# A change to a kernel

A Trainium2 kernel in raw Bass. Each change is traced through the code before it is run; then its result is given, and at the end why.

## The inputs

From the reference program:

~~~python
kernel_name = 'mk_adaln_d1_jaxref_r8_e6a3db'
~~~

The reference program's inputs, by name, type and shape:

~~~text
L0_attn_u: float32 [8, 512, 256]
L0_attn_in_proj_w: float32 [1156, 256]
L0_attn_in_proj_b: float32 [1156]
L0_attn_conv_w: float32 [640, 1, 4]
L0_attn_conv_b: float32 [640]
L0_attn_dt_bias: float32 [4]
L0_attn_A_log: float32 [4]
L0_attn_ln_w: float32 [512]
L0_attn_ln_b: float32 [512]
L0_attn_out_proj_w: float32 [256, 512]
L0_attn_out_proj_b: float32 [256]
L0_ffn_router_w: float32 [8, 256]
L0_ffn_w_gate_up: float32 [8, 256, 1024]
L0_ffn_w_down: float32 [8, 512, 256]
L0_ffn_shared_gate_up: float32 [256, 1024]
L0_ffn_shared_down: float32 [512, 256]
L0_c: float32 [8, 256]
L0_wmod: float32 [256, 1536]
~~~

## The kernel

This version passes the check below. Parts that the changes do not touch are left out, as marked.

~~~python
from contextlib import ExitStack
import concourse.bass as bass
from concourse import mybir
F32 = mybir.dt.float32
I32 = mybir.dt.int32
ALU = mybir.AluOpType
ACT = mybir.ActivationFunctionType
AX = mybir.AxisListType
P = 128
NB, SEQ, D = 8, 512, 256
NC = SEQ // P
H, HD, NS = 4, 128, 64
DI = H * HD
NT = 5
NPROJ = 2 * DI + 2 * NS + H
E, F = 8, 512
KD, KF, KI = D // P, F // P, DI // P
WE = KD * 2 * F + KF * D
# ... lines 19 to 34 left out
C_CMP = C_P + 1
C_I = C_CMP + TOK // P
C_OFF = C_I + NBLK * E
# ... lines 38 to 44 stand in the diff
        self.i, self.par = i, par
    def next(self):
        return Batch(self.i, 1) if self.par == 0 else Batch(self.i + 1, 0)
    def plus(self, k):
        return self if k == 0 else self.next().plus(k - 1)
    def num(self, add=0):
        return self.i * 2 + (self.par + add)
class Count:
    def __init__(self, sem, per, step=1):
        self.sem, self.per, self.step = sem, per, step
    def at(self, b, k):
        return b.i * (2 * self.per * self.step) + (self.per * b.par + k + 2 * self.per) * self.step
    def start(self, eng, batches=2):
        eng.sem_inc(self.sem, batches * self.per * self.step)
class Slot:
    def __init__(self, ap, full, free, uses):
        self.ap, self.uses = ap, uses
        self.full, self.free = Count(full, len(uses)), Count(free, len(uses))
    def index(self, use, mode):
        if mode == "pro":
            return [u for u in self.uses if u[0] == "A"].index(use)
        if mode == "last":
            return [u for u in self.uses if u[0] != "A"].index(use)
        return self.uses.index(use)
class Turn:
    def __init__(self, b, mode):
        self.b, self.mode = b, mode
        self.n = None if mode == "last" else b.next()
class Chain:
    def __init__(self, eng, count):
        self.eng, self.count, self.k, self.b = eng, count, 0, None
    def begin(self, b):
        self.b, self.k = b, 0
    def link(self, ins, apart=None):
# ... lines 79 to 85 left out
def build(nc, u, w_in, w_out, w_router, w_mod, c_t, w_experts, w_shared, cols_in, rows_in, consts_in, out):
    ctx = ExitStack()
    with ctx:
# ... lines 89 to 94 left out
        We = sb("We", [P, E * WE])
# ... lines 96 to 102 left out
        Wsg = Ws[:, 0:KD * 2 * F].rearrange("p (k n) -> p k n", k=KD)
        Wsd = Ws[:, KD * 2 * F:].rearrange("p (k n) -> p k n", k=KF)
        Xt = [early(NC * DI).rearrange("p (c n) -> p c n", c=NC) for _ in range(2)]
        Zs = [early(NC * DI).rearrange("p (c n) -> p c n", c=NC) for _ in range(2)]
        Win = early(KD * NPROJ).rearrange("p (k n) -> p k n", k=KD)
        xpre = [early(3 + SEQ) for _ in range(2)]
        Wout = sb("Wout", [P, KI, D])
        Wr = sb("Wr", [P, KD, E])
        Wmod = We[:, 0:KD * 6 * D].rearrange("p (k n) -> p k n", k=KD)
# ... lines 112 to 115 left out
        cT = sb("cT", [P, KD, NB])
        cTs = sb("cTs", [P, KD, NB])
        cth = sb("cth", [P, KD, NB])
# ... lines 119 to 121 left out
        negA = sb("negA", [P, H])
        dtb = sb("dtb", [P, H])
# ... lines 124 to 127 left out
        hT = sb("hT", [P, KD, SEQ])
# ... lines 129 to 132 left out
        CT = [early(SEQ) for _ in range(2)]
        Btok = [sb(f"Btok{q}", [P, NC, NS]) for q in range(2)]
        zh = [early(DI) for _ in range(2)]
        zth = [early(DI) for _ in range(2)]
        dts = sb("dts", [P, 8, NC * H])
        dt = [sb(f"dt{q}", [P, NC, H]) for q in range(2)]
        da = [sb(f"da{q}", [P, NC, H]) for q in range(2)]
        arhs = [early(H * P).rearrange("p (h l) -> p h l", h=H) for _ in range(NC)]
        Ex = [early(H * P).rearrange("p (h l) -> p h l", h=H) for _ in range(2)]
        ec = [sb(f"ec{c}", [P, 3 * H]) for c in range(NC)]
        Gm = early(P)
        Wm = early(H * P).rearrange("p (h l) -> p h l", h=H)
        Bh = early(H * NS).rearrange("p (h n) -> p h n", h=H)
        St = sb("St", [NS, H, HD])
# ... lines 147 to 151 left out
        mvy = [sb(f"mvy{q}", [P, 3]) for q in range(2)]
        mvx = [sb(f"mvx{q}", [P, 3]) for q in range(2)]
        power = sb("power", [P, NC])
        vl1 = sb("vl1", [P, NC])
        rs = [sb(f"ry{q}", [P, 2]) for q in range(2)]
        rs2 = [sb(f"rx{q}", [P, 2]) for q in range(2)]
# ... lines 158 to 162 left out
        h2T = sb("h2T", [P, KD, SEQ])
# ... lines 164 to 166 left out
        rt = sb("rt", [P, 4, NC, E])
# ... lines 168 to 178 left out
        mpre = h2T[0:NB, :, :].rearrange("b k n -> b (k n)")
# ... lines 180 to 186 left out
        bxT = [h2T[:, :, q * P:(q + 1) * P] for q in range(2)]
# ... lines 188 to 195 left out
        banks = {n: pb("ps" + n) for n in ("T0", "T1", "W0", "W1", "SG", "YD", "YO", "M")}
# ... lines 197 to 200 left out
        SG = slot("SG", banks["SG"][:, :], ["seg0"] + [f"{w}{c + k}" for c in range(NC - 1) for k, w in ((1, "seg"), (0, "dS"))])
        YD = slot("YD", banks["YD"][:, :], [f"yd{c}" for c in range(NC)] + ["Cg1", "Cg3"])
        YO = slot("YO", banks["YO"][:, :], ["g0", "g1"] + [f"{w}{c + k}" for c in range(1, NC - 1) for k, w in ((1, "g"), (0, "yo"))] + [f"yo{NC - 1}", "Cu1", "Cu3"])
        M = banks["M"]
        MM = slot("M", M[:, :], ["Adt", "op0", "op1", "op2", "op3", "rt", "rk"])
        SLOTS = [*T, *W, SG, YD, YO, MM]
        WHERE = {use: s for s in SLOTS for use in s.uses}
        def count(name, per, step=1):
            return Count(sem(name), per, step)
# ... lines 210 to 213 left out
        hT_ready = count("hT_ready", KD)
# ... lines 215 to 221 left out
        ec_ready = count("ec_ready", NC)
# ... lines 223 to 225 left out
        h2T_ready = count("h2T_ready", NC)
# ... lines 227 to 234 left out
        conv_ready = count("conv_ready", NT)
        xs_ready = count("xs_ready", NT)
# ... lines 237 to 243 stand in the diff
        modb_ready = count("modb_ready", 1)
        gab_ready = count("gab_ready", 1)
        ln1_stats = count("ln1_stats", 1)
        onehot_ready = count("onehot_ready", 1)
        gate_ready = count("gate_ready", 1)
        pos_ready = count("pos_ready", 1)
# ... lines 250 to 255 stand in the diff
        x1_stats = count("x1_stats", NC)
        ln1_power = count("ln1_power", 1)
        hn_ready = count("hn_ready", NC)
        arhs_ready = count("arhs_ready", NC)
        Bh_ready = count("Bh_ready", NC - 1)
        xg_ready = count("xg_ready", 1)
        h2_scaled = count("h2_scaled", NC)
        h2_ready = count("h2_ready", NC)
        h2g_ready = count("h2g_ready", NC)
        BY_ACT = [hT_ready, xpre_ready, tap_ready, th_ready, zth_ready, dte_ready, btok_ready, E_ready,
                  ec_ready, yn_ready, yT_ready, n2_ready, h2T_ready, gth_ready, gbrow_ready, fth_ready]
# ... lines 267 to 273 stand in the diff
        cth_done, cs_done, modmm_done, mod_set, mod_stored = (sem(n) for n in (
            "cth_done", "cs_done", "modmm_done", "mod_set", "mod_stored"))
# ... lines 276 to 279 left out
        scan_over, power_set, passed = sem("scan_over"), sem("power_set"), sem("passed")
        FIRST = Batch(0, 0)
        BEFORE = Batch(-1, 1)
        def opened(pe, t, use):
            s = WHERE[use]
            pe.wait_ge(s.free.sem, s.free.at(t.b, s.index(use, t.mode)))
            return s.ap
        def filled(eng, t, use):
            s = WHERE[use]
            eng.wait_ge(s.full.sem, s.full.at(t.b, s.index(use, t.mode) + 1))
            return s.ap
        def rows_left(eng, b):
            eng.wait_ge(scattered, b.i * (2 * 16 * NC) + 16 * (NC * b.par + 1))
        def emptied(eng, t, use):
            s = WHERE[use]
            eng.wait_ge(s.free.sem, s.free.at(t.b, s.index(use, t.mode) + 1))
        def fill(use, ins):
            ins.then_inc(WHERE[use].full.sem, 1)
        def empty(use, ins):
            ins.then_inc(WHERE[use].free.sem, 1)
        def wait(eng, count, b, k):
            eng.wait_ge(count.sem, count.at(b, k))
        def apart(eng):
            eng.sem_inc(passed, 1)
        def turns(eng, body):
# ... lines 305 to 308 left out
            body(Turn(Batch(NB // 2 - 1, 1), "last"), False)
# ... lines 310 to 347 left out
        def routed_tensor(pe):
# ... lines 349 to 351 left out
            def turn_block(b):
                landed(pe, bx_loaded, b)
                wait(pe, bxT_ready, b, -1)
                for k in range(KD):
                    ins = pe.transpose(banks[f"T{b.par}"][:, k * P:(k + 1) * P], bx[b.par][:, k * P:(k + 1) * P], ident)
                ins.then_inc(bturned.sem, 1)
            def gate_up(b):
                at = table(pe, 1, b, (E - 1) * WE)
                wait(pe, bxT_ready, b, 1)
                for ps, done, used_up, first in ((Gb[b.par], gfull, bhg_ready, 0), (Ub[b.par], ufull, bhid_ready, F)):
                    wait(pe, used_up, b, -1)
                    for k in range(KD):
                        ins = pe.matmul(ps[:, :], bxT[b.par][:, k, :], We[:, bass.ds(at + (2 * F * k + first), F)],
                                        start=(k == 0), stop=(k == KD - 1))
                    ins.then_inc(done.sem, 1)
            def turn_hidden(b):
                wait(pe, bhid_ready, b, 1)
                wait(pe, bhT_ready, b, 0)
                for k in range(KF):
                    ins = pe.transpose(banks["SG"][:, k * P:(k + 1) * P], bhid[b.par][:, k * P:(k + 1) * P], ident)
                ins.then_inc(hturned.sem, 1)
            def down(b):
# ... lines 374 to 376 left out
                for k in range(KF):
                    ins = pe.matmul(M[:, 0:D], bhT[b.par][:, k, :],
                                    We[:, bass.ds(at + (KD * 2 * F + D * k), D)], start=(k == 0), stop=(k == KF - 1))
# ... lines 380 to 393 left out
        def routed_scalar(act):
            for cnt in (bxT_ready, bth_ready, bhT_ready):
                cnt.start(act)
            def evac_block(b):
                wait(act, bturned, b, 1)
                act.activation(bxT[b.par], banks[f"T{b.par}"][:, 0:KD * P].rearrange("p (k n) -> p k n", k=KD), ACT.Copy)\
# ... lines 400 to 404 left out
            def evac_hidden(b):
                wait(act, hturned, b, 1)
                act.activation(bhT[b.par], banks["SG"][:, :].rearrange("p (k n) -> p k n", k=KF), ACT.Copy).then_inc(bhT_ready.sem, 1)
# ... lines 408 to 417 left out
        def routed_vector(dve):
# ... lines 419 to 428 left out
            link(dve.tensor_tensor(tabj[:, :, :], tab[:, 0, :].unsqueeze(2).broadcast_to([P, E, TOK // P]),
# ... lines 430 to 457 left out
            def combine(b):
                q = b.par
                wait(dve, dfull, b, 1)
                landed(dve, rest_loaded, b)
                dve.scalar_tensor_tensor(out=bt[q], in0=M[:, 0:D], scalar=0.5, in1=brest[q][:, D:2 * D],
                                         op0=ALU.mult, op1=ALU.mult).then_inc(bt_ready.sem, 1)
                wait(dve, bt_ready, b, 1)
                dve.tensor_tensor(bo[q], bt[q], brest[q][:, 0:D], ALU.add).then_inc(bo_ready.sem, 1)
            hidden(Batch(0, 0))
            def body(b, ahead):
                if ahead >= 1:
                    hidden(b.plus(1))
                combine(b)
# ... lines 471 to 500 left out
        def _(sp):
# ... lines 502 to 507 left out
            sp.dma_start(Wr[:, :, :], w_router).then_inc(consts_in_sb, 16)
# ... lines 509 to 519 left out
            def move_ct(n):
                wait(sp, xs_ready, n, 1)
                sp.dma_start(CT[n.par][0:NS, :], BCs[n.par][NS:2 * NS, :]).then_inc(ct_moved.sem, 16)
# ... lines 523 to 540 left out
            sp.wait_ge(scan_over, 1)
# ... lines 542 to 544 left out
        def _(pe):
            for s in SLOTS:
                s.full.start(pe, 1)
                s.free.start(pe, 1)
            def project_hT(t):
                wait(pe, hn_ready, t.n, NC)
                for k in range(KD):
                    ps = opened(pe, t, f"AhT{k}")
                    for c in range(NC):
                        ins = pe.transpose(ps[:, c * P:(c + 1) * P], hn[:, c, k * P:(k + 1) * P], ident)
                    fill(f"AhT{k}", ins)
            def project_dt(t):
                wait(pe, hT_ready, t.n, KD)
                ps = opened(pe, t, "Adt")
                for c in range(NC):
                    for k in range(KD):
                        ins = pe.matmul(ps[:, c * H:(c + 1) * H], hT[:, k, c * P:(c + 1) * P],
                                        Win[:, k, NPROJ - H:NPROJ], start=(k == 0), stop=(k == KD - 1))
                fill("Adt", ins)
            def project_x(t, name, first):
                ps = opened(pe, t, name)
                for k in range(KD):
                    ins = pe.matmul(ps, Win[:, k, first:first + P], hT[:, k, :], start=(k == 0), stop=(k == KD - 1))
                fill(name, ins)
            def project_z(t, c):
                ps = opened(pe, t, f"Az{c}")
                for k in range(KD):
                    ins = pe.matmul(ps, hT[:, k, c * P:(c + 1) * P], Win[:, k, 0:DI], start=(k == 0), stop=(k == KD - 1))
                fill(f"Az{c}", ins)
            def turn_B(t):
                wait(pe, xs_ready, t.n, 1)
                ps = opened(pe, t, "AtB")
                apart(pe)
                for c in range(NC):
                    ins = pe.transpose(ps[:, c * NS:(c + 1) * NS], BCs[t.n.par][0:NS, c * P:(c + 1) * P], ident[0:NS, 0:NS])
                fill("AtB", ins)
            def turn_x(t, j):
                wait(pe, xs_ready, t.n, j + 2)
                ps = opened(pe, t, f"AtX{j}")
                for c in range(NC):
                    ins = pe.transpose(ps[:, c * P:(c + 1) * P], xs[j % 2][:, c * P:(c + 1) * P], ident)
                fill(f"AtX{j}", ins)
            def piece(t, k):
                if not t.n:
                    return
                if k == 0:
                    project_hT(t)
                elif k == 1:
                    project_dt(t)
# ... lines 594 to 601 stand in the diff
                    turn_x(t, k - 5)
            def scan_1(t, c):
                b = t.b
# ... lines 605 to 608 left out
                ps = opened(pe, t, f"g{c}")
                fill(f"g{c}", pe.matmul(ps[:, 0:P], BCs[q][0:NS, cs], CT[q][0:NS, cs], start=True, stop=True))
                wait(pe, arhs_ready, b, c + 1)
                ps = opened(pe, t, f"seg{c}")
                fill(f"seg{c}", pe.matmul(ps, GT, arhs[c][:, :, :].rearrange("p h l -> p (h l)"), start=True, stop=True))
                ps = opened(pe, t, f"cu{c}")
                for k, m in enumerate((LE, GT, ONE)):
                    ins = pe.matmul(ps[:, k * H:(k + 1) * H], m, da[q][:, c, :], start=True, stop=True)
                fill(f"cu{c}", ins)
            def scan_2(t, c):
# ... lines 619 to 634 stand in the diff
                    for h in range(H):
                        ins = pe.matmul(ps[0:NS, h * HD:(h + 1) * HD], Bh[:, h, :], Xt[q][:, c, h * HD:(h + 1) * HD], start=True, stop=True)
                    fill(f"dS{c}", ins)
            def turn_y(t, c):
                wait(pe, yn_ready, t.b, c + 1)
                ps = opened(pe, t, f"yT{c}")
                for k in range(KI):
                    ins = pe.transpose(ps[:, k * P:(k + 1) * P], yn[c % 2][:, k * P:(k + 1) * P], ident)
                fill(f"yT{c}", ins)
            def project_y(t, c):
                wait(pe, yT_ready, t.b, c + 1)
                ps = opened(pe, t, f"op{c}")
                for k in range(KI):
                    ins = pe.matmul(ps[:, 0:D], yT[:, k, :], Wout[:, k, :], start=(k == 0), stop=(k == KI - 1))
                fill(f"op{c}", ins)
            def turn_h2(t, c):
                wait(pe, h2_ready, t.b, c + 1)
                ps = opened(pe, t, f"h2T{c}")
                for k in range(KD):
                    ins = pe.transpose(ps[:, k * P:(k + 1) * P], h2[:, c, k * P:(k + 1) * P], ident)
                fill(f"h2T{c}", ins)
            def gate_up(t, j):
                for name, first in ((f"Cg{j}", j * P), (f"Cu{j}", F + j * P)):
                    ps = opened(pe, t, name)
# ... lines 659 to 672 stand in the diff
                ps = opened(pe, t, "rk")
                oh = onehot[:, :, :].rearrange("p c e -> p (c e)")
                pe.matmul(ps[:, 0:NC * E], LT, oh, start=True, stop=True)
                fill("rk", pe.matmul(ps[:, NC * E:2 * NC * E], ONE, oh, start=True, stop=True))
# ... lines 677 to 679 left out
                for c in range(NC):
                    ps = opened(pe, t, f"dn{c}")
                    for j in range(KF):
                        ins = pe.matmul(ps[:, 0:D], hid[:, j, c * P:(c + 1) * P], Wsd[:, j, :], start=(j == 0), stop=(j == KF - 1))
# ... lines 684 to 706 stand in the diff
            for j, n in enumerate(("W0", "W1")):
                for k in range(KD):
                    ins = pe.matmul(banks[n][0:NB, :], cTs[:, k, :], Wmod[:, k, (j + 1) * 512:(j + 2) * 512], start=(k == 0), stop=(k == KD - 1))
            for j in range(4):
                for k in range(KD):
                    ins = pe.matmul(M[:, j * NB:(j + 1) * NB], Wmod[:, k, j * P:(j + 1) * P], cTs[:, k, :], start=(k == 0), stop=(k == KD - 1))
# ... lines 713 to 716 left out
                ins = pe.matmul(banks["YD"][:, 0:D], lnb_b[:, k, :], Wout[:, k, :], start=(k == 0), stop=(k == KI - 1))
            ins.then_inc(bmm_done, 1)
# ... lines 719 to 725 stand in the diff
                if rest and rest < len(s.uses):
                    pe.wait_ge(s.free.sem, s.free.at(BEFORE, len(s.uses) - rest))
                if rest:
                    pe.sem_inc(s.full.sem, rest)
                    pe.sem_inc(s.free.sem, rest)
# ... lines 731 to 734 left out
        def _(act):
            for cnt in BY_ACT:
                cnt.start(act)
            def evac_hT(t):
                wait(act, modb_ready, t.n, 1)
                for k in range(KD):
                    ps = filled(act, t, f"AhT{k}")
                    ins = act.activation(hT[:, k, :], ps, ACT.Identity, bias=modb[:, k:k + 1], scale=modb[:, 2 + k:3 + k])
                    empty(f"AhT{k}", ins)
                for k in range(KD):
                    emptied(act, t, f"AhT{k}")
                    act.sem_inc(hT_ready.sem, 1)
            def evac_x(t, q):
# ... lines 748 to 750 left out
                ps = filled(act, t, name)
# ... lines 752 to 754 left out
                act.sem_inc(WHERE[name].free.sem, 1)
# ... lines 756 to 765 left out
            def piece(t, k):
                if not t.n:
                    return
                n = t.n
                if k == 0:
                    evac_hT(t)
                if k == 1:
                    evac_x(t, 0)
                if k == 2:
                    wait(act, dtx_ready, n, 1)
                    act.activation(dts[:, 2, :], dts[:, 1, :], ACT.Exp, scale=-1.0).then_inc(dte_ready.sem, 1)
                    evac_x(t, 1)
                if 3 <= k <= 5:
                    if k == 5:
                        ps = filled(act, t, "AtB")
                        empty("AtB", act.activation(Btok[n.par][:, :, :].rearrange("p c n -> p (c n)"), ps[:, 0:NC * NS], ACT.Copy))
                        emptied(act, t, "AtB")
                        act.sem_inc(btok_ready.sem, 1)
                    tanh_x(t, k - 3)
                    evac_x(t, k - 1)
                if k == 6:
                    tanh_x(t, 3)
                if k == 7:
                    tanh_x(t, 4)
                    tanh_z(t, 0)
                if k == 8:
# ... lines 792 to 797 stand in the diff
                ps = filled(act, t, f"seg{c}")
                wait(act, W_ready, b, c - 1)
                act.activation(Ex[c % 2][:, :, :].rearrange("p h l -> p (h l)"), ps, ACT.Exp).then_inc(E_ready.sem, 1)
                ps = filled(act, t, f"cu{c}")
                act.activation(ec[c][:, :], ps[:, 0:3 * H], ACT.Exp).then_inc(ec_ready.sem, 1)
                wait(act, E_ready, b, c + 1)
                wait(act, ec_ready, b, c + 1)
                act.sem_inc(SG.free.sem, 1)
                act.sem_inc(WHERE[f"cu{c}"].free.sem, 1)
            def norm_y(t, c):
                wait(act, y_stats, t.b, c + 1)
                act.activation(yn[c % 2][:, :], y[c % 2][:, :], ACT.Identity, bias=rs[c % 2][:, 1:2], scale=rs[c % 2][:, 0:1]).then_inc(yn_ready.sem, 1)
            def evac_yT(t, c):
                ps = filled(act, t, f"yT{c}")
                act.activation(yT[:, :, :].rearrange("p k n -> p (k n)"), ps, ACT.Copy).then_inc(yT_ready.sem, 1)
                wait(act, yT_ready, t.b, c + 1)
                act.sem_inc(WHERE[f"yT{c}"].free.sem, 1)
            def norm_x1(t, c):
                wait(act, x1_stats, t.b, c + 1)
                wait(act, h2_ready, t.b, c - 1)
                act.activation(n2[c % 2][:, :], rowbuf[:, c, D:2 * D], ACT.Identity, bias=rs2[c % 2][:, 1:2], scale=rs2[c % 2][:, 0:1]).then_inc(n2_ready.sem, 1)
            def evac_h2T(t, c):
                ps = filled(act, t, f"h2T{c}")
                act.activation(h2T[:, :, c * P:(c + 1) * P], ps[:, 0:KD * P].rearrange("p (k n) -> p k n", k=KD), ACT.Copy).then_inc(h2T_ready.sem, 1)
                wait(act, h2T_ready, t.b, c + 1)
                act.sem_inc(WHERE[f"h2T{c}"].free.sem, 1)
# ... lines 824 to 845 stand in the diff
                act.wait_ge(mod_loaded[b.par], b.i * 16 + 16)
                for c in range(NC):
                    ins = act.activation(rowbuf[:, c, 2 * D:3 * D], mrow[b.par][:, 3, :], ACT.Copy)
                ins.then_inc(gbrow_ready.sem, 1)
                for j in range(KF):
                    ps = filled(act, t, f"Cg{j}")
                    wait(act, hid_ready, b, j - 1)
                    act.activation(th[j % 2][:, :], ps, ACT.Tanh, scale=0.5).then_inc(fth_ready.sem, 1)
            act.wait_ge(consts_in_sb, 96)
            act.activation(cth[:, :, :], cT[:, :, :], ACT.Tanh, scale=0.5).then_inc(cth_done, 1)
# ... lines 856 to 862 stand in the diff
        @block.vector
        def _(dve):
# ... lines 865 to 867 left out
            def ln1(b, count):
                cl.begin(b)
                dve.wait_ge(x_loaded[b.par], b.i * 16 + 16)
                wait(dve, hn_ready, b, 0)
# ... lines 872 to 879 left out
            def dt_1(t):
                n = t.n
                ps = filled(dve, t, "Adt")
                v = dts[:, 0, :].rearrange("p (c h) -> p c h", c=NC)
                empty("Adt", dve.tensor_tensor(v, ps[:, 0:NC * H].rearrange("p (c h) -> p c h", c=NC),
                                               dtb[:, :].unsqueeze(1).broadcast_to([P, NC, H]), ALU.add))
# ... lines 886 to 888 left out
            def dt_2(t):
# ... lines 890 to 903 left out
                dve.tensor_tensor(da[n.par][:, :, :], dt[n.par][:, :, :], negA[:, :].unsqueeze(1).broadcast_to([P, NC, H]),
# ... lines 905 to 915 left out
            def finish_x(t, q):
# ... lines 917 to 920 left out
                else:
                    o = xs[(q - 1) % 2][:, :]
                    if q >= 3:
                        filled(dve, t, f"AtX{q - 3}")
                dve.scalar_tensor_tensor(out=o, in0=th[q % 2][:, :], scalar=1.0, in1=acc[q % 2][:, :],
                                         op0=ALU.add, op1=ALU.mult).then_inc(xs_ready.sem, 1)
            def evac_X(t, j):
                n = t.n
                ps = filled(dve, t, f"AtX{j}")
                wait(dve, dt_ready, n, 1)
                dve.tensor_tensor(Xt[n.par][:, :, j * P:(j + 1) * P], ps.rearrange("p (c d) -> p c d", c=NC),
                                  dt[n.par][:, :, j:j + 1].broadcast_to([P, NC, P]), ALU.mult).then_inc(X_ready.sem, 1)
                wait(dve, X_ready, n, j + 1)
                dve.sem_inc(WHERE[f"AtX{j}"].free.sem, 1)
            def half_z(t, c):
                n = t.n
                ps = filled(dve, t, f"Az{c}")
# ... lines 938 to 941 left out
                dve.sem_inc(WHERE[f"Az{c}"].free.sem, 1)
# ... lines 943 to 947 left out
            def piece(t, k):
                if not t.n:
                    return
                if k == 0:
                    ca.begin(t.n)
                    wait(dve, hT_ready, t.n, 0)
                    dve.tensor_copy(modb[:, :], modc[:, :, bass.ds(t.n.num(), 1)].rearrange("p m a -> p (m a)")).then_inc(modb_ready.sem, 1)
                if k == 1:
                    dt_1(t)
                if k == 2:
                    conv(t, 0)
                    dt_2(t)
                if k == 3:
                    finish_x(t, 0)
                    conv(t, 1)
                if k == 4:
                    finish_x(t, 1)
                    conv(t, 2)
                if k == 5:
                    finish_x(t, 2)
                    conv(t, 3)
                if k == 6:
                    evac_X(t, 0)
                    finish_x(t, 3)
                    conv(t, 4)
                if k == 7:
                    evac_X(t, 1)
                    half_z(t, 0)
                    finish_x(t, 4)
                if k == 8:
# ... lines 978 to 987 stand in the diff
                    ca.end()
            def mask_g(t, c):
                ps = filled(dve, t, f"g{c}")
# ... lines 991 to 993 left out
            def mask_w(t, c):
                b = t.b
                wait(dve, E_ready, b, c + 1)
                dve.tensor_tensor(Wm[:, :, :], Ex[c % 2][:, :, :], Gm[:, :].unsqueeze(1).broadcast_to([P, H, P]), ALU.mult)\
                    .then_inc(W_ready.sem, 1)
            def combine(t, c):
                b = t.b
                q = c % 2
                yd = filled(dve, t, f"yd{c}")
                wait(dve, z_ready, b, c + 1)
                wait(dve, yn_ready, b, c - 1)
                if c > 0:
                    yo = filled(dve, t, f"yo{c}")
                    wait(dve, ec_ready, b, c + 1)
                    dve.tensor_tensor(y[q][:, :].rearrange("p (h d) -> p h d", h=H), yo.rearrange("p (h d) -> p h d", h=H),
                                      ec[c][:, 0:H].unsqueeze(2).broadcast_to([P, H, HD]), ALU.mult).then_inc(YO.free.sem, 1)
                    emptied(dve, t, f"yo{c}")
                    dve.tensor_tensor(y[q][:, :], y[q][:, :], yd, ALU.add).then_inc(YD.free.sem, 1)
                    emptied(dve, t, f"yd{c}")
                    cb_.link(dve.tensor_tensor(y[q][:, :], y[q][:, :], Zs[b.par][:, c, :], ALU.mult))
# ... lines 1014 to 1033 stand in the diff
                x1 = rowbuf[:, c, D:2 * D]
                if c == 0:
                    wait(dve, xg_ready, b, 1)
                    rows_left(dve, b)
                ps = filled(dve, t, f"op{c}")
                empty(f"op{c}", dve.tensor_tensor(t1[:, :], ps[:, 0:D], mrow[b.par][:, 0, :], ALU.mult))
                emptied(dve, t, f"op{c}")
                dve.tensor_tensor(x1, t1[:, :], xin[b.par][:, c, :], ALU.add).then_inc(x1_ready.sem, 1)
                wait(dve, x1_ready, b, c + 1)
                wait(dve, n2_ready, b, c - 1)
                cb_.link(dve.bn_stats(st[:, :], x1), apart)
                cb_.link(dve.bn_aggr(mvx[q][:, 0:2], st[:, :]))
                dve.tensor_scalar(mvx[q][:, 2:3], mvx[q][:, 1:2], EPS, None, ALU.add).then_inc(x1_var.sem, 1)
            def route(t):
                b = t.b
                ps = filled(dve, t, "rt")
                empty("rt", dve.tensor_copy(lg[:, :, :].rearrange("p c e -> p (c e)"), ps[:, 0:NC * E]))
                emptied(dve, t, "rt")
                cb_.link(dve.tensor_reduce(mx[:, 0, :], lg[:, :, :], AX.X, ALU.max))
                cb_.link(dve.tensor_tensor(rt[:, 0], lg[:, :, :], mx[:, 0, :].unsqueeze(2).broadcast_to([P, NC, E]), ALU.is_equal))
                cb_.link(dve.tensor_tensor(rt[:, 1], rt[:, 0], K[:, C_TIE:C_TIE + E].unsqueeze(1).broadcast_to([P, NC, E]), ALU.mult))
                cb_.link(dve.tensor_reduce(mx[:, 2, :], rt[:, 1], AX.X, ALU.max))
                dve.tensor_tensor(onehot[:, :, :], rt[:, 1], mx[:, 2, :].unsqueeze(2).broadcast_to([P, NC, E]), ALU.is_equal)\
                    .then_inc(onehot_ready.sem, 1)
            def place(t):
# ... lines 1059 to 1061 left out
                ps = filled(dve, t, "rk")
                for c in range(NC):
                    cb_.link(dve.tensor_tensor(carry[:, c + 1, :], carry[:, c, :], ps[:, (NC + c) * E:(NC + c + 1) * E], ALU.add))
                empty("rk", dve.tensor_tensor(rt[:, 2], carry[:, 0:NC, :],
# ... lines 1066 to 1068 left out
                cb_.link(dve.tensor_tensor(rt[:, 3], rt[:, 2], onehot[:, :, :], ALU.mult))
                cb_.link(dve.tensor_reduce(posf[:, :], rt[:, 3], AX.X, ALU.add))
# ... lines 1071 to 1074 left out
            def hidden(t, j):
                b = t.b
                wait(dve, fth_ready, b, j + 1)
                g, up = WHERE[f"Cg{j}"], WHERE[f"Cu{j}"]
# ... lines 1079 to 1081 left out
                filled(dve, t, f"Cu{j}")
                dve.tensor_tensor(hid[:, j, :], acc[j % 2][:, :], up.ap, ALU.mult).then_inc(hid_ready.sem, 1)
                wait(dve, hid_ready, b, j + 1)
                dve.sem_inc(up.free.sem, 1)
            def base(t, c):
                b = t.b
                ps = filled(dve, t, f"dn{c}")
# ... lines 1089 to 1093 left out
            def body(t, more):
                b = t.b
                cb_.begin(b)
                dve.wait_ge(mod_loaded[b.par], b.i * 16 + 16)
# ... lines 1098 to 1119 stand in the diff
                hidden(t, 1)
                if more:
                    ln1(Batch(b.i + 1, b.par), None)
# ... lines 1123 to 1142 left out
            link(dve.tensor_tensor(dtb[:, :], rowp[:, DTB:DTB + H], rowp[:, DTB2:DTB2 + H], ALU.add))
# ... lines 1144 to 1166 left out
                ins = dve.tensor_scalar(Wout[:, k, :], Wout[:, k, :], colp[:, LW + k:LW + k + 1], None, ALU.mult)
            link(ins)
            dve.wait_ge(mod_set, 3)
# ... lines 1170 to 1176 stand in the diff
            turns(dve, body)
            routed_vector(dve)
        @block.gpsimd
        def _(pool):
            for cnt in BY_POOL:
                cnt.start(pool)
            def normalise(b, before):
                wait(pool, ln1_stats, b, 1)
                if before:
                    filled(pool, before, "AhT1")
                pool.tensor_tensor(rs1[:, :], vl1[:, :], power[:, :], ALU.pow).then_inc(ln1_power.sem, 1)
                wait(pool, ln1_power, b, 1)
                apart(pool)
                for c in range(NC):
                    pool.tensor_scalar(hn[:, c, :], xin[b.par][:, c, :], mv1[:, c, 0:1], rs1[:, c:c + 1],
                                       ALU.subtract, ALU.mult).then_inc(hn_ready.sem, 1)
            def deviation(b, c, var, mvs, rss, powered, done):
                q = c % 2
                wait(pool, var, b, c + 1)
                pool.tensor_tensor(rss[q][:, 0:1], mvs[q][:, 2:3], power[:, 0:1], ALU.pow).then_inc(powered.sem, 1)
                wait(pool, powered, b, c + 1)
                apart(pool)
                pool.tensor_scalar(rss[q][:, 1:2], mvs[q][:, 0:1], rss[q][:, 0:1], -1.0, ALU.mult, ALU.mult).then_inc(done.sem, 1)
            def masked_a(t, c):
                n = t.n
                wait(pool, dt_ready, n, 1)
                if t.mode != "pro":
                    filled(pool, t, f"seg{c}")
                pool.tensor_tensor(arhs[c][:, :, :], LE.unsqueeze(1).broadcast_to([P, H, P]),
                                   da[n.par][:, c, :].unsqueeze(2).broadcast_to([P, H, P]), ALU.mult).then_inc(arhs_ready.sem, 1)
            def scale_B(t, c):
                b = t.b
                wait(pool, ec_ready, b, c + 1)
                if c == 0:
# ... lines 1211 to 1216 stand in the diff
                pool.tensor_tensor(h2[:, c, :], n2[c % 2][:, :], mrow[b.par][:, 1, :], ALU.mult).then_inc(h2_scaled.sem, 1)
                wait(pool, h2_scaled, b, c + 1)
                pool.tensor_tensor(h2[:, c, :], h2[:, c, :], mrow[b.par][:, 2, :], ALU.add).then_inc(h2_ready.sem, 1)
            def body(t, more):
                b = t.b
                pool.wait_ge(mod_loaded[b.par], b.i * 16 + 16)
                wait(pool, gab_ready, b, 1)
# ... lines 1224 to 1240 stand in the diff
                    pool.tensor_scalar(rowbuf[:, c, 0:D], h2[:, c, :], mx[:, 3, c:c + 1], None, ALU.mult).then_inc(h2g_ready.sem, 1)
                if more:
# ... lines 1243 to 1245 left out
                wait(pool, h2g_ready, b, NC)
# ... lines 1247 to 1261 left out
            for c in range(NC):
                masked_a(pro, c)
            turns(pool, body)
            routed_gpsimd(pool)
def kernel(**inputs):
# ... lines 1267 to 1279 left out
    rows = np.concatenate([g["L0_attn_in_proj_b"][:DI], g["L0_attn_in_proj_b"][NPROJ - H:], g["L0_attn_dt_bias"],
# ... lines 1281 to 1312 left out
~~~

## The check

Each version is built for the chip and then run in the instruction-level simulator with its race detector on. The run must end, and the outputs must be finite and agree with the reference within bounds. A version can fail by a data race, a semaphore race, a deadlock, NaN or inf, wrong values, a read of memory that it has not written, or a refusal by the build. The simulator fills memory that was never written with NaN and refuses most reads of bytes that still belong to an earlier tile. The race detector takes semaphore waits and drains, with what follows from them, as order. Queue order serves between TensorE's matmuls and transposes, except in the row-tile case below; on another engine it does not order a compute instruction's write after an earlier compute instruction's read, whatever the distance. It also counts as data races, when nothing orders them, two engines on one PSUM bank and 32-partition quadrant, reads included; two matmuls from different row tiles of one tiling mode into one bank and quadrant; and two Pool instructions in which different Q7 cores both read or both write the same 16 partitions, the cores being counted from each operand's start partition. A wait on an engine's compute instruction covers its earlier compute instructions. Most reads of SBUF or PSUM bytes last written under another tensor's name are refused, padding included.

## Change 1, to the kernel above

~~~diff
--- before.py
+++ after.py
@@ -38,7 +38,8 @@
 C_E = C_OFF + NBLK * E
 NCONST = C_E + E
 T_ORDER = ["cu0", "cu1", "AhT0", "AhT1", "cu2", "yT0", "cu3", "yT1", "AtB", "h2T0", "AtX0", "yT2", "AtX1", "h2T1",
-           "AtX2", "yT3", "AtX3", "h2T2", "h2T3", "dn0", "dn1", "dn2", "dn3"]
+           "AtX2", "yT3", "h2T2", "AtX3", "h2T3", "dn0", "dn1", "dn2", "dn3"]
+PIECES = 11
 W_ORDER = ["AxB", "Ax0", "Ax1", "Ax2", "Ax3", "Az0", "Az1", "Az2", "Az3", "Cg0", "Cu0", "Cg2", "Cu2"]
 class Batch:
     def __init__(self, i, par):
@@ -237,7 +238,6 @@
         X_ready = count("X_ready", H)
         zh_ready = count("zh_ready", NC)
         W_ready = count("W_ready", NC)
-        S_ready = count("S_ready", NC - 1)
         y_var = count("y_var", NC)
         x1_var = count("x1_var", NC)
         x1_ready = count("x1_ready", NC)
@@ -250,6 +250,8 @@
         hid_ready = count("hid_ready", KF)
         base_ready = count("base_ready", NC)
         z_ready = count("z_ready", NC)
+        S_ready = count("S_ready", NC - 1)
+        S_decayed = count("S_decayed", NC - 2)
         y_power = count("y_power", NC)
         y_stats = count("y_stats", NC)
         x1_power = count("x1_power", NC)
@@ -267,7 +269,7 @@
         BY_DVE = [dve_a, dve_b, dve_l, dtx_ready, dt_ready, conv_ready, xs_ready, X_ready, zh_ready, W_ready,
                   S_ready, y_var, x1_ready, x1_var, modb_ready, gab_ready, ln1_stats, onehot_ready,
                   gate_ready, pos_ready, hid_ready, base_ready, z_ready]
-        BY_POOL = [y_power, y_stats, x1_power, x1_stats, ln1_power, hn_ready, arhs_ready, Bh_ready, xg_ready, h2_scaled, h2_ready, h2g_ready]
+        BY_POOL = [S_decayed, y_power, y_stats, x1_power, x1_stats, ln1_power, hn_ready, arhs_ready, Bh_ready, xg_ready, h2_scaled, h2_ready, h2g_ready]
         consts_in_sb = sem("consts_in_sb")
         win_in, wout_in, ws_in = sem("win_in"), sem("wout_in"), sem("ws_in")
         we_low, we_high = sem("we_low"), sem("we_high")
@@ -594,8 +596,10 @@
                     project_x(t, "AxB", 2 * DI)
                 elif k < 6:
                     project_x(t, f"Ax{k - 2}", DI + (k - 2) * P)
-                else:
+                elif k < 8:
                     project_z(t, k - 6)
+                elif k > 8:
+                    project_z(t, k - 7)
                 if k == 4:
                     turn_B(t)
                 if 5 <= k < 9:
@@ -619,16 +623,16 @@
                 b = t.b
                 q = b.par
                 wait(pe, W_ready, b, c + 1)
-                if c > 0:
-                    wait(pe, S_ready, b, c)
-                    ps = opened(pe, t, f"yo{c}")
-                    fill(f"yo{c}", pe.matmul(ps, CT[q][0:NS, c * P:(c + 1) * P], St[:, :, :].rearrange("n h p -> n (h p)"), start=True, stop=True))
                 if c == 0:
                     wait(pe, X_ready, b, H)
                 ps = opened(pe, t, f"yd{c}")
                 for h in range(H):
                     ins = pe.matmul(ps[:, h * HD:(h + 1) * HD], Wm[:, h, :], Xt[q][:, c, h * HD:(h + 1) * HD], start=True, stop=True)
                 fill(f"yd{c}", ins)
+                if c > 0:
+                    wait(pe, S_ready, b, c)
+                    ps = opened(pe, t, f"yo{c}")
+                    fill(f"yo{c}", pe.matmul(ps, CT[q][0:NS, c * P:(c + 1) * P], St[:, :, :].rearrange("n h p -> n (h p)"), start=True, stop=True))
                 if c < NC - 1:
                     wait(pe, Bh_ready, b, c + 1)
                     ps = opened(pe, t, f"dS{c}")
@@ -659,14 +663,15 @@
                     for k in range(KD):
                         ins = pe.matmul(ps, Wsg[:, k, first:first + P], h2T[:, k, :], start=(k == 0), stop=(k == KD - 1))
                     fill(name, ins)
+            def route(t, c):
+                wait(pe, h2T_ready, t.b, c + 1)
+                ps = opened(pe, t, "rt") if c == 0 else WHERE["rt"].ap
+                for k in range(KD):
+                    ins = pe.matmul(ps[:, c * E:(c + 1) * E], h2T[:, k, c * P:(c + 1) * P], Wr[:, k, :], start=(k == 0), stop=(k == KD - 1))
+                if c == NC - 1:
+                    fill("rt", ins)
             def mlp(t):
                 b = t.b
-                wait(pe, h2T_ready, b, NC)
-                ps = opened(pe, t, "rt")
-                for c in range(NC):
-                    for k in range(KD):
-                        ins = pe.matmul(ps[:, c * E:(c + 1) * E], h2T[:, k, c * P:(c + 1) * P], Wr[:, k, :], start=(k == 0), stop=(k == KD - 1))
-                fill("rt", ins)
                 gate_up(t, 0)
                 gate_up(t, 1)
                 wait(pe, onehot_ready, b, 1)
@@ -684,23 +689,28 @@
                     fill(f"dn{c}", ins)
             def body(t, more):
                 scan_1(t, 0)
-                for s in range(NC + 2):
+                for s in range(NC):
                     if s < NC - 1:
                         scan_1(t, s + 1)
-                    if 1 <= s < NC + 1:
+                    scan_2(t, s)
+                    if s > 0:
                         turn_y(t, s - 1)
-                    if s < NC + 1:
-                        piece(t, 2 * s)
-                    else:
-                        piece(t, 2 * NC + 1)
-                    if s < NC:
-                        scan_2(t, s)
-                    if 2 <= s:
+                    piece(t, 2 * s)
+                    if s > 1:
                         turn_h2(t, s - 2)
-                    if s < NC:
-                        piece(t, 2 * s + 1)
-                    if 1 <= s < NC + 1:
+                    if s > 0:
                         project_y(t, s - 1)
+                    piece(t, 2 * s + 1)
+                turn_y(t, NC - 1)
+                turn_h2(t, NC - 2)
+                piece(t, 8)
+                project_y(t, NC - 1)
+                piece(t, 9)
+                piece(t, 10)
+                for c in range(NC - 1):
+                    route(t, c)
+                turn_h2(t, NC - 1)
+                route(t, NC - 1)
                 mlp(t)
             pe.wait_ge(consts_in_sb, 96)
             pe.wait_ge(cs_done, 2)
@@ -719,7 +729,7 @@
             pe.wait_ge(setup_ready, 1)
             pe.wait_ge(win_in, 16)
             pro = Turn(BEFORE, "pro")
-            for k in range(2 * NC + 2):
+            for k in range(PIECES):
                 piece(pro, k)
             for s in SLOTS:
                 rest = len([v for v in s.uses if v[0] != "A"])
@@ -792,6 +802,7 @@
                     tanh_z(t, 1)
                 if k == 9:
                     tanh_z(t, 2)
+                if k == 10:
                     tanh_z(t, 3)
             def exps(t, c):
                 b = t.b
@@ -824,22 +835,26 @@
             def body(t, more):
                 b = t.b
                 exps(t, 0)
-                for s in range(NC + 2):
+                for s in range(NC):
                     if s < NC - 1:
                         exps(t, s + 1)
-                    if 2 <= s:
+                    if s > 1:
                         norm_x1(t, s - 2)
-                    if 1 <= s < NC + 1:
+                    if s > 0:
                         evac_yT(t, s - 1)
-                    if s < NC + 1:
-                        piece(t, 2 * s)
-                    if 2 <= s:
+                    piece(t, 2 * s)
+                    if s > 1:
                         evac_h2T(t, s - 2)
-                    if s == NC + 1:
-                        piece(t, 2 * NC + 1)
-                    if s < NC:
-                        piece(t, 2 * s + 1)
-                        norm_y(t, s)
+                    norm_y(t, s)
+                    piece(t, 2 * s + 1)
+                norm_x1(t, NC - 2)
+                evac_yT(t, NC - 1)
+                evac_h2T(t, NC - 2)
+                piece(t, 8)
+                norm_x1(t, NC - 1)
+                piece(t, 9)
+                piece(t, 10)
+                evac_h2T(t, NC - 1)
                 wait(act, onehot_ready, b, 1)
                 act.activation(mx[:, 1, :], mx[:, 0, :], ACT.Tanh, scale=0.5).then_inc(gth_ready.sem, 1)
                 rows_left(act, b)
@@ -856,7 +871,7 @@
             act.activation(negA[:, :], rowp[:, AL:AL + H], ACT.Exp).then_inc(neg_done, 1)
             act.wait_ge(setup_ready, 1)
             pro = Turn(BEFORE, "pro")
-            for k in range(2 * NC + 2):
+            for k in range(PIECES):
                 piece(pro, k)
             turns(act, body)
             routed_scalar(act)
@@ -978,10 +993,11 @@
                     evac_X(t, 2)
                     half_z(t, 1)
                     finish_z(t, 0)
+                if k == 9:
                     evac_X(t, 3)
-                if k == 9:
                     half_z(t, 2)
                     finish_z(t, 1)
+                if k == 10:
                     half_z(t, 3)
                     finish_z(t, 2)
                     finish_z(t, 3)
@@ -1014,20 +1030,21 @@
                 else:
                     dve.tensor_tensor(y[q][:, :], yd, Zs[b.par][:, c, :], ALU.mult).then_inc(YD.free.sem, 1)
                     emptied(dve, t, f"yd{c}")
-                if c < NC - 1:
-                    ps = filled(dve, t, f"dS{c}")
-                    if c == 0:
-                        dve.tensor_copy(St[:, :, :].rearrange("n h p -> n (h p)"), ps[0:NS, :]).then_inc(S_ready.sem, 1)
-                    else:
-                        for h in range(H):
-                            ins = dve.scalar_tensor_tensor(out=St[:, h, :], in0=St[:, h, :], scalar=ec[c][0:NS, 2 * H + h:2 * H + h + 1],
-                                                           in1=ps[0:NS, h * HD:(h + 1) * HD], op0=ALU.mult, op1=ALU.add)
-                        ins.then_inc(S_ready.sem, 1)
-                    wait(dve, S_ready, b, c + 1)
-                    dve.sem_inc(SG.free.sem, 1)
                 cb_.link(dve.bn_stats(st[:, :], y[q][:, :]), apart)
                 cb_.link(dve.bn_aggr(mvy[q][:, 0:2], st[:, :]))
                 dve.tensor_scalar(mvy[q][:, 2:3], mvy[q][:, 1:2], EPS, None, ALU.add).then_inc(y_var.sem, 1)
+            def state(t, c):
+                b = t.b
+                flat = St[:, :, :].rearrange("n h p -> n (h p)")
+                if c > 0:
+                    wait(dve, S_decayed, b, c)
+                ps = filled(dve, t, f"dS{c}")
+                if c == 0:
+                    dve.tensor_copy(flat, ps[0:NS, :]).then_inc(S_ready.sem, 1)
+                else:
+                    dve.tensor_tensor(flat, flat, ps[0:NS, :], ALU.add).then_inc(S_ready.sem, 1)
+                wait(dve, S_ready, b, c + 1)
+                dve.sem_inc(SG.free.sem, 1)
             def residual(t, c):
                 b = t.b
                 q = c % 2
@@ -1098,22 +1115,22 @@
                 dve.tensor_tensor(gab[:, :], mrow[b.par][:, 0, :], brow[:, :], ALU.mult).then_inc(gab_ready.sem, 1)
                 mask_g(t, 0)
                 mask_w(t, 0)
-                for s in range(NC + 2):
+                for s in range(NC):
                     if s < NC - 1:
                         mask_g(t, s + 1)
-                    if s < NC + 1:
-                        piece(t, 2 * s)
-                    else:
-                        piece(t, 2 * NC + 1)
-                    if s < NC:
-                        combine(t, s)
-                        if t.mode == "last" and s == NC - 1:
-                            dve.sem_inc(scan_over, 1)
-                        if s < NC - 1:
-                            mask_w(t, s + 1)
-                        piece(t, 2 * s + 1)
-                    if 1 <= s < NC + 1:
+                    combine(t, s)
+                    if s < NC - 1:
+                        state(t, s)
+                    if s < NC - 1:
+                        mask_w(t, s + 1)
+                    piece(t, 2 * s)
+                    if s > 0:
                         residual(t, s - 1)
+                    piece(t, 2 * s + 1)
+                piece(t, 8)
+                residual(t, NC - 1)
+                piece(t, 9)
+                piece(t, 10)
                 route(t)
                 hidden(t, 0)
                 place(t)
@@ -1170,7 +1187,7 @@
             dve.sem_inc(setup_ready, 1)
             ln1(FIRST, None)
             pro = Turn(BEFORE, "pro")
-            for k in range(2 * NC + 2):
+            for k in range(PIECES):
                 piece(pro, k)
                 if k == 2:
                     ln1(Batch(0, 1), None)
@@ -1211,6 +1228,10 @@
                     wait(pool, btok_ready, b, 1)
                 pool.tensor_tensor(Bh[:, :, :], Btok[b.par][:, c, :].unsqueeze(1).broadcast_to([P, H, NS]),
                                    ec[c][:, H:2 * H].unsqueeze(2).broadcast_to([P, H, NS]), ALU.mult).then_inc(Bh_ready.sem, 1)
+            def decay(t, c):
+                filled(pool, t, f"yo{c}")
+                pool.tensor_tensor(St[:, :, :], St[:, :, :], ec[c][0:NS, 2 * H:3 * H].unsqueeze(2).broadcast_to([NS, H, HD]),
+                                   ALU.mult).then_inc(S_decayed.sem, 1)
             def modulate(t, c):
                 b = t.b
                 wait(pool, n2_ready, b, c + 1)
@@ -1224,17 +1245,25 @@
                 scale_B(t, 0)
                 pool.tensor_tensor(xin[b.par][:, :, :], xin[b.par][:, :, :], gab[:, :].unsqueeze(1).broadcast_to([P, NC, D]),
                                    ALU.add).then_inc(xg_ready.sem, 1)
-                for s in range(NC + 2):
-                    if 2 <= s:
+                for s in range(NC):
+                    if s > 1:
                         modulate(t, s - 2)
-                        if t.n:
-                            masked_a(t, s - 2)
-                    if s < NC:
-                        deviation(b, s, y_var, mvy, rs, y_power, y_stats)
+                    if 0 < s < NC - 1:
+                        decay(t, s)
+                    deviation(b, s, y_var, mvy, rs, y_power, y_stats)
                     if s < NC - 2:
                         scale_B(t, s + 1)
-                    if 1 <= s < NC + 1:
+                    if s > 1 and t.n:
+                        masked_a(t, s - 2)
+                    if s > 0:
                         deviation(b, s - 1, x1_var, mvx, rs2, x1_power, x1_stats)
+                modulate(t, NC - 2)
+                deviation(b, NC - 1, x1_var, mvx, rs2, x1_power, x1_stats)
+                if t.n:
+                    masked_a(t, NC - 2)
+                modulate(t, NC - 1)
+                if t.n:
+                    masked_a(t, NC - 1)
                 wait(pool, gate_ready, b, 1)
                 apart(pool)
                 for c in range(NC):
~~~

### Trace

1. Hunks in order.
- T_ORDER puts h2T2 before AtX3; PIECES = 11 is added.
- S_ready is declared later; S_decayed is new, per = NC - 2 = 2, in BY_POOL.
- PE piece: Az0 and Az1 at k = 6, 7; none at 8; Az2 and Az3 at 9, 10.
- PE scan_2: yd before yo.
- PE rt matmuls become route(t, c), in bank M.
- The PE body is unrolled after s = 3; the prologue runs 11 pieces.
- ACT: tanh_z(3) moves to k = 10, and the body is reordered.
- DVE: evac_X(3) goes to k = 9, and z2/z3 handling to 9/10.
- DVE: the state update leaves combine for state(); its multiply moves to Pool's decay(). The DVE body is rewritten, without the `scan_over` lines.
- Pool: decay is added and the body reordered.

2. T slots. Does PE's issue order match T_ORDER? By hand: cu0; s=0: cu1, AhT0, AhT1; s=1: cu2, yT0; s=2: cu3, yT1, AtB (piece 4), h2T0, AtX0 (piece 5); s=3: yT2, AtX1, h2T1, AtX2; tail: yT3, h2T2, AtX3 (piece 8), h2T3, then dn0..3. This is the new list exactly. How T splits it into slots is left out, but any in-order split remains consistent on the producer side.

3. SG, YO, YD and M. SG wants seg0, seg1, dS0, seg2, dS1, seg3, dS2; scan_1(s+1) then scan_2(s) gives that. YO wants g0, g1, g2, yo1, g3, yo2, yo3, then Cu1 and Cu3; PE gives the same. YD takes yd0..3 regardless of the yd/yo swap. M wants Adt, op0..op3, rt, rk; route(0) opens rt after project_y(3), and its `opened` waits for DVE to empty op3. Only route(3) fills rt. These close.

4. W slots. W_ORDER starts with AxB, Ax0..3, Az0..3. PE: pieces 2 to 5 give AxB, Ax0..2; what about Ax3? The branch `elif k < 6: project_x(t, f"Ax{k - 2}", ...)` follows the one for k == 1. AxB sits in the preceding branch; with k - 2 and k = 2..5 the names are Ax0..Ax3, and AxB falls at an earlier k. Correcting the start of this step: AxB is in piece 1, matching ACT's `evac_x(t, 0)` at k == 1. Az0..3 follow in 6, 7, 9, 10. ACT's tanh_z is at 7, 8, 9, 10, and DVE's half_z at 7, 8, 9, 10: each is at or after its producer piece.

5. AtX3. PE fills it in piece 8, after `wait(pe, xs_ready, t.n, j + 2)` = 5, and finish_x(4) is in DVE piece 7. DVE empties it in piece 9. h2T3 comes later. No circle.

6. decay on Pool. Who wrote St before it? state(c-1) increments S_ready; PE waits `wait(pe, S_ready, b, c)`, runs yo{c} and fills; Pool waits `filled(pool, t, f"yo{c}")`. For c=1 this orders both the DVE write and the PE read before the in-place write. ec[1] is covered by scale_B(1) at s=0, whose `wait(pool, ec_ready, b, c + 1)` precedes decay(1) at s=1; ec[2] by scale_B(2) at s=1. Operands are SBUF with 64 partitions starting at 0, so the Trainium skill's rule that GpSimd has no PSUM access is kept. Each core works on the partitions it owns in both tensors.

7. state on DVE. For c=1 it waits for S_decayed at k=1, for c=2 at k=2; Count per = 2 and two decays per batch (`0 < s < NC - 1` is s=1, 2) agree, and BY_POOL starts the count. The add takes one PSUM and one SBUF tensor. Values: St*decay + dS, same as before. In the next batch state(0) overwrites St; combine(3) has already waited for yo3 on DVE, and S_decayed = 2 was awaited in state(2). Ordered.

8. Does ACT overwrite ec while decay reads it? The next cu needs PE's `wait(pe, arhs_ready, b, c + 1)`; masked_a(0) for the next batch is issued at s=2 after decay(2), and masked_a(1) and masked_a(2) later still. A wait on a Pool compute instruction covers its earlier compute instructions, so this closes.

9. Circular wait through one batch? s=1: PE cu2, yd1, yo1; Pool decay(1) needs only yo1; DVE combine(1), state(1) proceed. dS1 needs Bh_ready 2, from scale_B(1) at Pool s=0, after deviation(0), fed by combine(0). s=2: Pool modulate(0) waits for n2_ready 1, from ACT norm_x1(0) after exps(3). exps(3) needs seg3, which needs SG freed by state(1), already reachable. Then decay(2), state(2). s=3: seg work is over; turn_y(2), h2T1 progress. Tail: residual(3) follows DVE piece 8, whose AtX2 and Az1 were filled at PE piece 7; PE's project_y(3) comes after its piece 8, needing yT3 and the emptied op2. ACT norm_x1(3) needs x1_stats 4, from Pool's deviation after residual(3); pieces 9 and 10 follow on PE, ACT and DVE. Main turns progress.

10. The removed block in the DVE body held `if t.mode == "last" and s == NC - 1:` / `dve.sem_inc(scan_over, 1)`. Is the increment set down again? The new DVE body runs mask_g, combine, state, mask_w, piece, residual, piece, then pieces 8 to 10 and route; no scan_over. No added line on PE, ACT or Pool increments it either. Its reader stays: `sp.wait_ge(scan_over, 1)` on SP, with the semaphore made by `scan_over, power_set, passed = sem("scan_over"), ...` and with no start() call on it.

11. Could an undisplayed line increment it? The diff is the whole change, so such a line would be in the old code as well. The old threshold is 1 and the old DVE line contributed 1 once, in the last turn; a second increment would have let the wait pass by either one, which the passing version's race check excludes if unordered. The printed lines show a sole producer. The semaphore stays at 0.

12. Consequence. SP stops at that wait after its batch loop. Whatever it issues behind it never starts. Even if the other engines needed nothing from SP, SP's own stream cannot end, so the run cannot end.

13. Weighing. The moved state update, slot orders and counts close, with no race seen before the last turn. The wait on scan_over with its increment deleted fails on every schedule. The forecast is a hang at the end of the last scan, with SP waiting for `scan_over` to reach 1. The remaining doubt lies in the unprinted lines.

Verdict before the run: it deadlocks (chance of passing: 4 in 100).

### Result

The version failed with a data race.

~~~text
RaceCondition: Single-core race (core 0)
WRITE(We) without proper synchronization with prior op READ(We) which is PE instruction #85, but this WRITE is only synchronized with PE instructions through #84.
Prior Instruction I-462 :  PE Matmult wait:S[SG_free]>=R[PE_tmp_459] out=[dt.float32@psSG_set:[[512, 64], [1, 128]]] in=[dt.float32@We_set+3072:[[24576, 128], [1, 128]], dt.float32@We_set+23438:[[24576, 128], [1, 64]]] start_tensor_calc=True stop_tensor_calc=True tile_size=(128, 64) tile_position=(0, 0) 
Current Instruction I-5559 :  PL TensorTensor wait:S[ec_ready]>=R[Pool_tmp_5556] out=[dt.float32@We_set+23438:[[24576, 128], [1, 256]]] in=[dt.float32@Btok0_set+64:[[256, 128], [0, 4], [1, 64]], dt.float32@ec1_set+4:[[12, 128], [1, 4], [0, 64]]] op=AluOpType.mult  update:S[Bh_ready]++1
  Fil
~~~

## Trying a fix

The Pool write I-5559 (`Btok0` offset 64, `ec1`) is `scale_B(t, 1)` refilling `Bh`. PE instruction #85, I-462, is the first matmul of `dS0`, still reading `Bh` at `We_set+23438`; the write is ordered only through #84. The message is cut after that. Before the change `combine` waited for `dS0` ahead of its `y_var` increment, so `deviation(0)` carried that order to `scale_B(1)`. With the update in `state`, after `combine`, `y_var` no longer implies `dS0`. `scale_B(2)` has the same gap: `decay(1)` covers `yo1`, not `dS1`. The refill itself needs a wait on the previous `dS`; moving `y_var` back would put the state update ahead of the statistics again. Step 10's lost `scan_over` increment is a second fault and is put back after `combine`.

~~~diff
--- before.py
+++ after.py
@@ -1122,4 +1122,6 @@
                     if s < NC - 1:
                         state(t, s)
+                    if t.mode == "last" and s == NC - 1:
+                        dve.sem_inc(scan_over, 1)
                     if s < NC - 1:
                         mask_w(t, s + 1)
@@ -1227,4 +1229,6 @@
                 if c == 0:
                     wait(pool, btok_ready, b, 1)
+                else:
+                    filled(pool, t, f"dS{c - 1}")
                 pool.tensor_tensor(Bh[:, :, :], Btok[b.par][:, c, :].unsqueeze(1).broadcast_to([P, H, NS]),
                                    ec[c][:, H:2 * H].unsqueeze(2).broadcast_to([P, H, NS]), ALU.mult).then_inc(Bh_ready.sem, 1)
~~~

`fill` increments on the last matmul of each `dS`, so both refills follow every read of `Bh`; `scale_B(0)` follows the prior `state(2)` through `gab_ready`. No circle appears: `dS0` needs only `scale_B(0)`, and `dS1` only `scale_B(1)`. No count changes, as PE already increments that semaphore. The last `combine` still waits for `yd3` and `yo3` before `scan_over`. The risk is another order once carried by `y_var`, or one in left-out lines. Chance of passing: 80 in 100.

The patched version passed the check.

The pass confirms that both hunks together clear the reported race and end the run; the patched version was not run on a chip. It cures the fault at the reuse of `Bh`, since the refill now waits for the last matmul that reads the old contents. The forecast's "`dS0` needs only `scale_B(0)`" is false beyond Pool's part: PE also waits for `W_ready`, `X_ready` and a free SG. Neither hunk ran alone, so the need for the `scan_over` hunk rests on the code.

## Why change 1 failed

The deciding rule, that a write must be ordered after an earlier read on another engine, comes from the message. `Bh` has one buffer; what protected it was `filled(dve, t, f"dS{c}")` inside `combine`, inherited by Pool through `y_var`. The Trainium skill's architecture overview calls unsynchronised access by parallel engines a real hazard, so a chip could compute a wrong dS too (not run).

The trace in hindsight. Step 9 came closest: "dS1 needs Bh_ready 2, from scale_B(1) at Pool s=0, after deviation(0), fed by combine(0)". It followed that chain for progress only and never asked who still reads the `Bh` that `scale_B(1)` overwrites. `Bh = early(H * NS)` shows no second buffer. Step 7 checked the moved block's own operands but not the waits that other engines inherited from it. Step 13's "no race seen before the last turn" therefore missed one.

The missing `scan_over` increment in steps 10 to 12 is a genuine second fault by the printed lines. The first message came earlier, so that hang was not seen in a run, and the patched version restores the increment. The forecast named the wrong failure, because the race arises at the first `scale_B(1)`, long before the last turn.

To carry over. When a wait is moved out from in front of a semaphore increment, list every engine that waits on that increment and check which later accesses, such as the refill of `Bh` here, relied on the moved wait for their order after an earlier read or write of the same bytes.
